# A change to a kernel

A Trainium2 kernel in raw Bass. Each change is traced through the code before it is run; then its result is given, and at the end why.

## The inputs

From the reference program:

~~~python
kernel_name = 'mk_xattn_seq_d2_seqx_r8_e5b3ff'
~~~

The reference program's inputs, by name, type and shape:

~~~text
x: float32 [8, 56, 256]
ctx_2048: float32 [8, 1500, 256]
mask_BxS2_bf1: bool [8, 1500]
L0_xattn_ln1_scale: float32 [256]
L0_xattn_ln1_offset: float32 [256]
L0_xattn_wq1: float32 [256, 2048]
L0_xattn_bq1: float32 [2048]
L0_xattn_wk1: float32 [256, 2048]
L0_xattn_bk1: float32 [2048]
L0_xattn_wv1: float32 [256, 2048]
L0_xattn_bv1: float32 [2048]
L0_xattn_wo1: float32 [2048, 256]
L0_xattn_bo1: float32 [256]
L0_xattn_bias_k1: float32 [1, 1, 16, 128]
L0_xattn_bias_v1: float32 [1, 1, 16, 128]
L0_xattn_ln2_scale: float32 [256]
L0_xattn_ln2_offset: float32 [256]
L0_xattn_wq2: float32 [256, 2048]
L0_xattn_bq2: float32 [2048]
L0_xattn_wk2: float32 [256, 2048]
L0_xattn_bk2: float32 [2048]
L0_xattn_wv2: float32 [256, 2048]
L0_xattn_bv2: float32 [2048]
L0_xattn_wo2: float32 [2048, 256]
L0_xattn_bo2: float32 [256]
L0_xattn_bias_k2: float32 [1, 1, 16, 128]
L0_xattn_bias_v2: float32 [1, 1, 16, 128]
L0_xattn_ln_mlp_scale: float32 [256]
L0_xattn_ln_mlp_offset: float32 [256]
L0_xattn_w_fc1: float32 [256, 1024]
L0_xattn_b_fc1: float32 [1024]
L0_xattn_w_fc2: float32 [1024, 256]
L0_xattn_b_fc2: float32 [256]
L1_xattn_Wq: float32 [256, 256]
L1_xattn_Wk: float32 [256, 256]
L1_xattn_Wv: float32 [256, 256]
L1_xattn_Wo: float32 [256, 256]
L1_xattn_ln_gamma: float32 [256]
L1_xattn_ln_beta: float32 [256]
L1_xattn_gate: float32 [1]
~~~

## The kernel

This version passes the check below. Parts that the changes do not touch are left out, as marked.

~~~python
from contextlib import ExitStack
import concourse.bass as bass
from concourse import mybir
ALU = mybir.AluOpType
ACT = mybir.ActivationFunctionType
F32 = mybir.dt.float32
F16 = mybir.dt.float16
BF16 = mybir.dt.bfloat16
U8 = mybir.dt.uint8
AX_X = mybir.AxisListType.X
B, Q, D, T, H, F = 8, 56, 256, 1500, 16, 1024
P = 128
DC = D // P
NQ = B * Q
R = H * Q
RT = R // P
NT = -(-T // P)
TC = NT * P
LAST = T - (NT - 1) * P
TILES = B * RT
QP = NQ // 4
NB = 3
CW = T // NB
TPB = NT // NB
HPC = 4
WCH = H // HPC
L = 3
KD = 128
KA = D // H
HW = 4
NW = H // HW
WR = HW * Q
# ... lines 33 to 38 stand in the diff
VSLOTS = 30
KSLOTS = 6
UNIT = 2 * D
# ... lines 42 to 45 left out
LAG = 2
MASKED = 1e30
FC = F // P
WINDOWS = [sorted({r // WR for r in (s * P, s * P + P - 1)}) for s in range(RT)]
# ... lines 50 to 65 left out
def build(nc, x_t, ctx_nat, ctx_t, ctx_p, mask, pack, vrows, gate, wq, wk, wv, wo, wkv2, wq2, wo2, w1, w2, scratch, out):
    es = ExitStack()
    with es:
        def sb(name, shape, dt=F32):
            return es.enter_context(nc.sbuf_tensor(name, shape, dt))
        def sem(name):
            return es.enter_context(nc.semaphore(name))
        qc = sb("qc", [P, B, DC * R])
        qs16 = qc[:, :, :].bitcast(F16).rearrange("p b (s c r) -> p b s c r", s=2, c=DC)
# ... lines 75 to 78 left out
        probT_bytes = NT * R * 2 * 2
        core = sb("core", [P, (VSLOTS + KSLOTS) * UNIT // 2 + probT_bytes // 4])
# ... lines 81 to 101 stand in the diff
        at += 2 * TC
        pT = arena[:, at:at + 2 * TC].bitcast(F16).rearrange("p (i j r) -> p i j r", i=2, j=2 * NT)
        at += 2 * TC
        av = arena[:, at:at + 2 * D].bitcast(F16).rearrange("p (i n) -> p i n", i=2)
        hring = prob[:, :, :].rearrange("p i t -> p (i t)")[:, 0:4 * NQ].bitcast(F16)\
# ... lines 107 to 110 left out
        std = sb("std", [P, NQ])
        xT = sb("xT", [P, DC, NQ])
# ... lines 113 to 127 stand in the diff
        epsc = sb("epsc", [P, 2])
        warm = sb("warm", [P, 1])
        mx3 = sb("mx3", [P, 2, 4])
        nmax = sb("nmax", [P, 2, 1])
        sum3 = sb("sum3", [P, 2, 4])
        rsc = sb("rsc", [P, 4, 2])
        ptokc = sb("ptokc", [P, TILES])
# ... lines 135 to 142 left out
        at = 2 * OFF[NW]
# ... lines 144 to 152 left out
        woa = spare[:, 4 * DC * UNIT:6 * DC * UNIT].bitcast(F32).rearrange("p (w e) -> p w e", w=NW)
        kvraw = core[:, 0:DC * UNIT].rearrange("p (c e) -> p c e", c=DC)
        kvg = core[:, DC * UNIT:2 * DC * UNIT].rearrange("p (c e) -> p c e", c=DC)
# ... lines 156 to 160 left out
        vbias = sb("vbias", [WC, NW])
        obias = sb("obias", [P, DC])
        SC = es.enter_context(nc.psum_tensor("SC", [P, 6 * 512], F32))
        S = [SC[:, i * 512:(i + 1) * 512] for i in range(NB)]
        TB = [SC[:, i * 512:(i + 1) * 512] for i in (3, 4)]
        M = SC[:, 5 * 512:6 * 512]
# ... lines 167 to 174 left out
        kv_centred = sem("kv_centred")
# ... lines 176 to 192 left out
        vb_ready = sem("vb_ready")
        ob_mm = sem("ob_mm")
        ob_ready = sem("ob_ready")
# ... lines 196 to 205 left out
        bvd_ready = sem("bvd_ready")
        bvm_ready = sem("bvm_ready")
# ... lines 208 to 240 left out
        exp_done = sem("exp_done")
        sum_ready = sem("sum_ready")
        pv_done = sem("pv_done")
        ph_hi = sem("ph_hi")
        ph_lo = sem("ph_lo")
        pt_full = [sem(f"pt_full{k}") for k in range(2)]
        av_hi = sem("av_hi")
        av_lo = sem("av_lo")
        av_full = [sem(f"av_full{k}") for k in range(2)]
        rinv_ready = sem("rinv_ready")
        scale_ready = sem("scale_ready")
        ptok_done = sem("ptok_done")
        tok_turned = sem("tok_turned")
        tok_moved = sem("tok_moved")
# ... lines 255 to 260 stand in the diff
        ln_step = sem("ln_step")
        ln_step2 = sem("ln_step2")
# ... lines 263 to 266 left out
        ah_mm = sem("ah_mm")
        wo_mm = sem("wo_mm")
# ... lines 269 to 274 left out
        q_hi = sem("q_hi")
        q_lo = sem("q_lo")
        ah_hi = sem("ah_hi")
        ah_lo = sem("ah_lo")
# ... lines 279 to 287 left out
        chunks = []
        W_Q, W_O = [], []
        for l in range(2):
            W_Q.append(len(chunks))
            for n in range(2 * WCH):
# ... lines 293 to 299 stand in the diff
            n = i // 2
            w = chunks[n][0].shape[1] // 2
# ... lines 302 to 307 left out
        SLOT_UNITS = [(0, 1, 2), (3, 4), (5, 6, 7), (8, 9), (10, 11), (), ()]
# ... lines 309 to 331 left out
            return SC[:, 0:T]
        def col(name, c):
# ... lines 334 to 339 stand in the diff
        @block.sync
        def _(sp):
            def weights(lo, hi):
                for n in range(lo, hi):
                    if n >= 4:
                        sp.wait_ge(w_lo, 2 * (n - 3))
                    src = chunks[n][0]
                    sp.dma_start(wring[:, n % 4, 0:src.shape[1]], src).then_inc(w_full[n % 4], 16)
            def piece(l, b, k, natural):
                if l < 2:
                    n = 8 * (B * l + b) + (4 if natural else 0) + k
                    if n >= 4:
                        sp.wait_ge(stage_free, n - 3)
                    if B * l + b > B and not natural:
                        sp.wait_ge(stats_done, 4 * (b - 1) + k + 1)
                else:
                    sp.wait_ge(stage_free, 16 * B + 4 * b + k - 3)
                    if b == 0:
                        sp.wait_ge(stats_done, 4 * (B - 1) + k + 1)
                if natural:
                    src = ctx_nat[b, :, k * JP * D:(k + 1) * JP * D]
                    dst = stage[:, k, :]
                elif l == 2:
                    src = ctx_p[b, :, k * DC * PW:(k + 1) * DC * PW]
                    dst = stage[:, k, :]
                else:
                    w = T * DC // PIECES
                    src = ctx_t[b, :, k * w:(k + 1) * w]
# ... lines 368 to 393 left out
            def loads(g, s):
# ... lines 395 to 401 left out
                if g == 2 * B - 1 and s == 3:
                    sp.wait_ge(pv_done, RT * g)
                    sp.dma_start(kvraw, wkv2.rearrange("p (c e) -> p c e", c=DC)).then_inc(in_kv, 16)
            def turn_keys(g):
                b, k = divmod(g, PIECES)
                sp.wait_ge(m_lo, 3 * g + 3)
                if b >= 2:
                    sp.wait_ge(as_score, RT * (b - 1))
                at = (VSLOTS + 3 * g % KSLOTS) * UNIT
                o = kst[:, b % 2, k * JP:(k + 1) * JP, :, :].rearrange("p j w t -> p (j w) t")
                sp.dma_start_transpose(o, core16[:, at:at + JP * UNIT]).then_inc(kt_full[g % 2], 16)
            def turn_audio(y):
                b, s = divmod(y, RT)
                i = y % 2
                sp.wait_ge(aph_lo, y + 1)
# ... lines 417 to 422 stand in the diff
                token_row(l, 1)
                for x in range(TILES + LAG + 1):
# ... lines 425 to 430 stand in the diff
                        loads(B * l + b, s)
                        if s == 0 and 1 <= b < B - 1:
# ... lines 433 to 443 stand in the diff
            weights(0, 4)
            for k in range(PIECES):
                piece(0, 0, k, False)
            sp.dma_start(tg[:, 0:1], gate.broadcast_to([P, 1])).then_inc(in_gate, 16)
# ... lines 448 to 458 left out
            sp.dma_start(wqa.rearrange("p c w e -> p (c w e)"), wq2).then_inc(in_qo, 16)
            sp.dma_start(woa.rearrange("p w e -> p (w e)"), wo2).then_inc(in_qo, 16)
# ... lines 461 to 473 left out
            for c in range(DC):
                sp.wait_ge(x_ready, 3 * DC + c + 1)
                sp.dma_start(out[:, c, :], xT[:, c, :]).then_inc(out_done, 16)
            sp.wait_ge(out_done, 16 * DC)
        @block.gpsimd
        def _(pool):
            steps = [0]
            def link(ins):
                steps[0] += 1
                ins.then_inc(pool_step, 1)
                pool.wait_ge(pool_step, steps[0])
            nc.gpsimd.memset(one[:, :], 1.0)
            nc.gpsimd.memset(rowbuf[:, 0:R], 0.0)
# ... lines 487 to 492 stand in the diff
            pool.wait_ge(bkd_ready, 1)
            for l in range(2):
                for i in range(2):
                    src = bkd16[:, l, i, :].unsqueeze(2).broadcast_to([P, H, H])
                    ins = nc.gpsimd.affine_select(out=bkm[:, l, i, :, :], in_=src, compare_op=ALU.is_equal, fill=0.0,
                                                  base=0, pattern=[[1, H], [-1, H]], channel_multiplier=0)
                ins.then_inc(const_ready, 1)
            def split(g, natural):
                l, b = divmod(g, B)
                par = g % 2
                if g >= 2:
                    if natural:
                        pool.wait_ge(pv_done, RT * (g - 1))
                    else:
                        pool.wait_ge(score_ready, 3 * RT * (g - 1))
                for k in range(PIECES):
                    pool.wait_ge(stage_full[k], 16 * slot_uses(l, b, natural))
                    if natural:
                        src = stageN[:, k, :, :]
                        hi, lo = (nat[:, par, i, k * JP:(k + 1) * JP, :] for i in range(2))
                    else:
                        w = T * DC // PIECES
                        src = stageT[:, k, :]
# ... lines 516 to 520 left out
            link(nc.gpsimd.affine_select(out=hm8[:, :], in_=hm8[:, :], compare_op=ALU.is_ge, fill=0.0, base=0,
                                         pattern=[[-KA, 2 * HW]], channel_multiplier=1))
            link(nc.gpsimd.affine_select(out=hm8[:, :], in_=hm8[:, :], compare_op=ALU.is_ge, fill=0.0, base=KA - 1,
                                         pattern=[[KA, 2 * HW]], channel_multiplier=-1))
            link(nc.gpsimd.tensor_tensor(hm[:, :], hm8[:, 0:HW], hm8[:, HW:2 * HW], ALU.add))
            nc.gpsimd.tensor_scalar(hms[:, :], hm[:, :], 1.0 / PROB_SCALE, None, ALU.mult).then_inc(const_ready, 1)
            def split_audio(b, k):
                if b == 0:
                    pool.wait_ge(score_ready, 3 * RT * (2 * B - 1))
                else:
                    pool.wait_ge(m_mm, NT * (b - 1) + JP * (k + 1))
# ... lines 532 to 535 left out
                nc.gpsimd.tensor_tensor(lo, stage[:, k, :], hi, ALU.subtract).then_inc(stage_free, 1)
            def spread_queries(b):
                pool.wait_ge(aq_lo, NW)
                if b >= 2:
                    pool.wait_ge(as_score, RT * (b - 1))
                for w in range(NW):
                    for h in range(HW):
                        c0 = OFF[w] + (HW * w + h) * Q - BASE[w]
                        ins = nc.gpsimd.tensor_scalar(qbd[:, b % 2, :, c0:c0 + Q], qhl[:, w, :, b * Q:(b + 1) * Q],
# ... lines 545 to 565 stand in the diff
                if b + 1 < B:
                    pool.wait_ge(pad_ready, 1)
# ... lines 568 to 572 left out
        def _(pe):
            def mm(o, a, c, start, stop, skip=False):
                return nc.tensor.matmul(o, a, c, start=start, stop=stop, skip_group_check=skip)
# ... lines 576 to 597 left out
            def weights_in(n, half=1):
                pe.wait_ge(w_lo, 2 * n + half + 1)
                return w16[:, n % 4, :, :]
            def mm3(o, a, c, start, stop):
                for n, (i, j) in enumerate(PASSES):
                    ins = mm(o, a(i), c(j), start and n == 0, stop and n == 2)
                return ins
# ... lines 605 to 637 left out
            def scores(l, x):
# ... lines 639 to 645 left out
                for c in range(NB):
# ... lines 647 to 650 left out
                    bank = SETS[t % 2][c]
# ... lines 652 to 663 left out
            def weigh(l, x):
# ... lines 665 to 669 left out
                pe.wait_ge(pt_full[i], 16 * (t // 2 + 1))
                if t >= 2:
                    pe.wait_ge(av_lo, t - 1)
                for j in range(NT):
                    w = width(j)
                    for n, (pi, ci) in enumerate(((0, 0), (1, 0), (0, 1))):
                        ins = mm(PV[i][:, 0:D], pT[0:w, i, pi * NT + j, :], nat[0:w, par, ci, j, :],
                                 j == 0 and n == 0, j == NT - 1 and n == 2)
                ins.then_inc(pv_done, 1)
            def attention(l):
# ... lines 680 to 689 stand in the diff
                if j % JP == 0:
                    pe.wait_ge(stage_free, 16 * B + PIECES * b + k + 1)
# ... lines 692 to 695 left out
                if n == NT:
                    pe.wait_ge(m_lo, NT)
                    pe.wait_ge(aq_lo, NW)
# ... lines 699 to 707 left out
            def audio_scores(y):
# ... lines 709 to 715 left out
                for c in range(NB):
                    at = c * 512
                    o = SC[:, at:at + 512].rearrange("p (j t) -> p j t", t=P)
                    n, last = 0, 2 * len(WINDOWS[s]) - 1
# ... lines 720 to 726 left out
            def audio_average(b, w):
# ... lines 728 to 733 left out
                if w == 0:
                    pe.wait_ge(m_lo, NT * (b + 1))
# ... lines 736 to 741 left out
            def audio_attention():
                for y in range(RT * B + 3):
# ... lines 744 to 746 left out
                    if b + 1 < B:
                        for j in SLOT_UNITS[s][0:1]:
                            unit(NT * (b + 1) + j, y)
                    if at_slot(SLOT_WINDOWS, y):
                        audio_average(*at_slot(SLOT_WINDOWS, y))
# ... lines 752 to 805 stand in the diff
                for n in LN_UNITS[at + 1]:
                    unit(n, None)
# ... lines 808 to 861 left out
        def _(act):
# ... lines 863 to 882 left out
            def weights_high(i):
                n = i // 2
                act.wait_ge(w_full[n % 4], 16 * (n // 4 + 1))
                if n >= 4:
                    act.wait_ge(*chunks[n - 4][1])
                raw, hi, _ = split_of(i)
                nc.scalar.activation(hi, raw, ACT.Copy, scale=W_SCALE).then_inc(w_hi, 1)
# ... lines 890 to 918 left out
            def probs_high(t):
                i = t % 2
                act.wait_ge(exp_done, 3 * t + 3)
                if t >= 2:
                    act.wait_ge(pt_full[i], 16 * (t // 2))
                nc.scalar.activation(ph[:, i, 0:T], prob[:, i, 0:T], ACT.Copy, scale=UP).then_inc(ph_hi, 1)
            def average_high(t):
                i = t % 2
                act.wait_ge(pv_done, t + 1)
                act.wait_ge(scale_ready, t + 1)
                if t >= 2:
                    act.wait_ge(av_full[i], 16 * (t // 2))
                nc.scalar.activation(av[:, i, 0:D], PV[i][:, 0:D], ACT.Copy, scale=rsc[:, t % 4, 1:2]).then_inc(av_hi, 1)
            def attention(l):
                for x in range(TILES + LAG + 1):
                    t = TILES * l + x
                    if x > LAG:
                        average_high(t - LAG - 1)
                    if x < TILES:
                        for c in range(NB):
# ... lines 939 to 950 stand in the diff
                if n % JP == 0 and g >= 2:
                    act.wait_ge(kt_full[g % 2], 16 * (g // 2))
                if n >= VSLOTS:
                    act.wait_ge(apv_done, NW * ((n - VSLOTS) // NT + 1))
# ... lines 955 to 961 left out
            def audio_high(y):
# ... lines 963 to 966 left out
                nc.scalar.activation(aph[:, i, 0:T], prob[:, i, 0:T], ACT.Copy, scale=rsc[:, y % 4, 1:2]).then_inc(aph_hi, 1)
# ... lines 968 to 971 left out
            def mask_addend(b, par):
                act.wait_ge(mask_term, 4 * b + 4)
                nc.scalar.activation(maskb[:, par, :], mask8[:, :], ACT.Identity, scale=MASKED,
                                     bias=anym[:, 3:4]).then_inc(mask_ready, 1)
            def audio_attention():
                for y in range(RT * B + 1):
                    b, s = divmod(y, RT)
                    units = SLOT_UNITS[s] if b + 1 < B else ()
                    last = SLOT_UNITS[s - 1][1:] if s > 0 and b + 1 < B else ()
# ... lines 981 to 986 left out
                    for j in units[0:1]:
                        unit_high(NT * (b + 1) + j, y)
                    if s == 5 and b + 1 < B:
# ... lines 990 to 1002 stand in the diff
                        nc.scalar.activation(rstd[:, :], stt[:, 0, :], ACT.Sqrt, scale=W_SCALE ** 2, bias=epsc[:, 1:2])\
                            .then_inc(sd_ready, 1)
                    if l == 1 and h == 4:
                        for c in range(DC):
                            act.wait_ge(kv_centred, c + 1)
# ... lines 1008 to 1015 stand in the diff
            query_projection(0)
# ... lines 1017 to 1019 left out
            query_projection(1)
# ... lines 1021 to 1027 stand in the diff
                if at == 2:
                    table(ACT.Gelu)
# ... lines 1030 to 1035 left out
            for f in range(FC):
# ... lines 1037 to 1039 left out
                nc.scalar.activation(hid[:, f % 2, :], TB[f % 2][:, 0:NQ], ACT.Gelu, scale=1.0 / W_SCALE,
                                     bias=col("b_fc1", f)).then_inc(f1_act, 1)
# ... lines 1042 to 1056 left out
        def _(dve):
            def layer_norm(n, fill=lambda at: None):
# ... lines 1059 to 1069 left out
                for c in range(DC):
                    nc.vector.scalar_tensor_tensor(xc[:, c, :], xc[:, c, :], col(f"ln_scale{n}", c), rs,
                                                   ALU.mult, ALU.mult).then_inc(xn_ready, 1)
                for c in range(DC):
                    dve.wait_ge(h_hi, DC * n + c + 1)
                    nc.vector.scalar_tensor_tensor(hT[:, 1, c, :], xc[:, c, :], col(f"ln_offset{n}", c),
                                                   hT[:, 0, c, :], ALU.add, ALU.subtract).then_inc(h_ready, 1)
                fill(2)
            def weights_low(i):
# ... lines 1079 to 1092 stand in the diff
                        for c in range(DC):
                            n = DC * (H * l + h - 1) + c
                            dve.wait_ge(qp_hi, n + 1)
                            hi, lo = (qs16[:, :, i, c, (h - 1) * Q:h * Q] for i in range(2))
                            nc.vector.scalar_tensor_tensor(
                                lo, QB[n % 4][:, 0:NQ].rearrange("p (b q) -> p b q", b=B), QK_SCALE, hi,
                                ALU.mult, ALU.subtract).then_inc(qp_lo, 1)
                dve.wait_ge(tok_hi, l + 1)
                nc.vector.scalar_tensor_tensor(tok_hl[:, 1, :], M[0:H, 0:NQ], QK_SCALE, tok_hl[:, 0, :],
                                               ALU.mult, ALU.subtract).then_inc(tok_ready, 1)
# ... lines 1103 to 1105 left out
            def average_low(t):
                i = t % 2
                dve.wait_ge(av_hi, t + 1)
                nc.vector.scalar_tensor_tensor(av[:, i, D:2 * D], PV[i][:, 0:D], rsc[:, t % 4, 1:2], av[:, i, 0:D],
                                               ALU.mult, ALU.subtract).then_inc(av_lo, 1)
# ... lines 1111 to 1113 left out
            def context_variance():
# ... lines 1115 to 1118 left out
                ln_link(nc.vector.scalar_tensor_tensor(stt[:, 1, :], stt[:, 1, :], D / 4.0, stt[:, 1, :],
                                                       ALU.mult, ALU.mult), 3)
                nc.vector.tensor_tensor(stt[:, 0, :], stt[:, 0, :], stt[:, 1, :], ALU.add).then_inc(ln_step2, 1)
                dve.wait_ge(ln_step2, 1)
# ... lines 1123 to 1132 stand in the diff
                        dve.wait_ge(sd_ready, 1)
                        nc.vector.reciprocal(rstd[:, :], rstd[:, :]).then_inc(rstd_ready, 1)
                    if l == 1 and h == 0:
                        dve.wait_ge(in_kv, 16)
                        for c in range(DC):
                            nc.vector.tensor_scalar(kvg[:, c, :], kvraw[:, c, :], col("gamma", c), None, ALU.mult)\
                                .then_inc(kv_scaled, 1)
# ... lines 1140 to 1152 stand in the diff
                nc.vector.tensor_reduce(mx3[:, t % 2, c:c + 1], SETS[t % 2][c][:, 0:w], AX_X, ALU.max)\
                    .then_inc(max_part, 1)
            def audio_maximum(y):
# ... lines 1156 to 1161 left out
                nc.vector.tensor_scalar(nmax[:, i, :], mx3[:, i, 0:1], -1.0, None, ALU.mult).then_inc(as_negmax, 1)
# ... lines 1163 to 1215 left out
            def mask_term_of(b):
                dve.wait_ge(mask_sum, b + 1)
                base = 4 * b
# ... lines 1219 to 1228 left out
            def attention(l):
                for x in range(TILES + LAG + 1):
# ... lines 1231 to 1244 left out
                        row_maximum(t)
                    if x > LAG:
# ... lines 1247 to 1254 stand in the diff
                    b, s = divmod(y, RT)
                    units = SLOT_UNITS[s] if b + 1 < B else ()
                    last = SLOT_UNITS[s - 1][1:] if s > 0 and b + 1 < B else ()
# ... lines 1258 to 1285 left out
            def add_output(l):
                if l < 2:
                    dve.wait_ge(wo_mm, H * (l + 1))
# ... lines 1289 to 1291 left out
                for c in range(DC):
# ... lines 1293 to 1296 left out
                    nc.vector.scalar_tensor_tensor(xT[:, c, :], o[:, 0:NQ], sc, xT[:, c, :],
                                                   ALU.mult, ALU.add).then_inc(x_ready, 1)
            dve.wait_ge(in_pack, 32)
            for l in range(2):
                a, c = PACK["bias_k", l], PACK["bk", l]
                ins = nc.vector.tensor_tensor(bkd[:, l, :], pk[:, a:a + H], pk[:, c:c + H], ALU.subtract)
# ... lines 1303 to 1315 stand in the diff
                    v = pk[:, PACK[n, l]:PACK[n, l] + H]
                    ins = nc.vector.tensor_scalar(v, v, W_SCALE, None, ALU.mult)
# ... lines 1318 to 1375 left out
_L0 = "L0_xattn_"
_L1 = "L1_xattn_"
def kernel(**inputs):
# ... lines 1379 to 1390 left out
    def by_model_rows(w):
        return w.reshape(DC, P, WCH, -1).transpose(2, 1, 0, 3).reshape(WCH, P, -1)
    def by_head_rows(w):
# ... lines 1394 to 1399 stand in the diff
        "ctx_nat": np.pad(ctx, ((0, 0), (0, TC - T), (0, 0))).reshape(B, NT, P, D).transpose(0, 2, 1, 3)
        .reshape(B, P, NT * D),
        "ctx_t": ctx.reshape(B, T, DC, P).transpose(0, 3, 2, 1).reshape(B, P, DC * T),
        "ctx_p": np.pad(ctx, ((0, 0), (0, TC - T), (0, 0))).reshape(B, PIECES, PW, DC, P).transpose(0, 4, 1, 3, 2)
# ... lines 1404 to 1411 stand in the diff
        "aw_q": by_rows(np.tile(a[_L1 + "Wq"].T.reshape(D, NW, 1, WC), (1, 1, 2, 1)).reshape(D, NW * P)),
        "aw_o": np.tile(a[_L1 + "Wo"].T.reshape(NW, 1, WC, D), (1, 2, 1, 1)).transpose(1, 2, 0, 3).reshape(P, NW * D),
        "wk0": by_head_rows(a[_L0 + "wk1"].T), "wk1": by_head_rows(a[_L0 + "wk2"].T),
# ... lines 1415 to 1421 left out
    for name, v in arrays.items():
        v = np.ascontiguousarray(v)
        feed[f"in_{name}_dram"] = v
        args[name] = nc.dram_tensor(f"in_{name}_dram", v.shape, mybir.dt.from_np(v.dtype), kind="ExternalInput").ap()
    out = nc.dram_tensor("out_0_dram", (P, DC, NQ), F32, kind="ExternalOutput").ap()
    args["scratch"] = nc.dram_tensor("scratch_dram", (B * R,), F32).ap()
# ... lines 1428 to 1433 left out
~~~

## The check

Each version is built for the chip and then run in the instruction-level simulator with its race detector on. The run must end, and the outputs must be finite and agree with the reference within bounds. A version can fail by a data race, a semaphore race, a deadlock, NaN or inf, wrong values, a read of memory that it has not written, or a refusal by the build. The simulator fills memory that was never written with NaN and refuses most reads of bytes that still belong to an earlier tile.

## Change 1, to the kernel above

~~~diff
--- before.py
+++ after.py
@@ -33,6 +33,9 @@
 WC = HW * KA
 W_SCALE = 64.0
 TOK_SCALE = 16.0
+TOK_ROWS = (0, 32, 64)
+HEADS_AHEAD = 4
+HEADS_IN_TAIL = 3
 PIECES = 4
 JP = NT // PIECES
 PW = JP * P
@@ -81,21 +84,26 @@
         core16 = core[:, :].bitcast(F16)
         nat = core16[:, 0:2 * 2 * NT * D].rearrange("p (i s j d) -> p i s j d", i=2, s=2, j=NT)
         arena = core[:, (VSLOTS + KSLOTS) * UNIT // 2:]
-        at = VSLOTS * UNIT // 2
+        at = 2 * NT * UNIT // 2
+        stats = core[:, at:at + B * NT * 6].rearrange("p (b j n) -> p b j n", b=B, j=NT)
+        at += B * NT * 6
+        bvm = core[:, at:at + H * P // 2].bitcast(F16).rearrange("p (h k) -> p h k", h=H)
+        at += H * P // 2
         bkm = core[:, at:at + 2 * 2 * H * H // 2].bitcast(F16).rearrange("p (l i h g) -> p l i h g", l=2, i=2, h=H)
         at += 2 * 2 * H * H // 2
-        vr = core[0:H, at:at + 2 * 2 * P].rearrange("p (l i k) -> p l i k", l=2, i=2)
+        vr = core[:, at:at + 2 * 2 * P].rearrange("p (l i k) -> p l i k", l=2, i=2)
         at += 2 * 2 * P
-        bvd = core[0:H, at:at + 2 * P].rearrange("p (l k) -> p l k", l=2)
-        at = 2 * NT * UNIT // 2
-        stats = core[:, at:at + B * NT * 6].rearrange("p (b j n) -> p b j n", b=B, j=NT)
+        bvd = core[:, at:at + 2 * P].rearrange("p (l k) -> p l k", l=2)
+        at += 2 * P
+        bvd16 = core[:, at:at + P].bitcast(F16).rearrange("p (l k) -> p l k", l=2)
+        at += P
+        assert at <= (VSLOTS + KSLOTS) * UNIT // 2
         probT = arena.bitcast(F16).rearrange("p (x r) -> p x r", x=2 * NT)
         prob = sb("prob", [P, 2, T + 4])
         WSL = DC * HPC * P
         at = 4 * WSL
         wring = arena[:, 0:at].rearrange("p (k n) -> p k n", k=4)
         w16 = arena[:, at:2 * at].bitcast(F16).rearrange("p (k s n) -> p k s n", k=4, s=2)
-        bvm = arena[0:H, 2 * at:2 * at + H * P].bitcast(F16).rearrange("p (s h k) -> p s h k", s=2, h=H)
         hT = arena[:, 2 * at:2 * at + DC * NQ].bitcast(F16).rearrange("p (s c n) -> p s c n", s=2, c=DC)
         at = 4 * WSL
         ph = arena[:, at:at + 2 * TC].bitcast(F16).rearrange("p (i n) -> p i n", i=2)
@@ -113,15 +121,15 @@
         pk = sb("pk", [P, NPACK])
         bkd = sb("bkd", [P, 2, H])
         bkd16 = sb("bkd16", [P, 2, 2, H], F16)
-        bvd16 = vr[:, 0, :, :].rearrange("p i k -> p (i k)").bitcast(F16).rearrange("p (l s k) -> p l s k", l=2, s=2)
         small = sb("small", [P, 4 * NQ])
         tok_hl = small[0:H, 0:NQ].bitcast(F16).rearrange("p (s n) -> p s n", s=2)
         rowbuf = sb("rowbuf", [P, 2 * R])
         tokrow = rowbuf[:, 0:R].bitcast(F16).rearrange("p (i r) -> p i r", i=2)
         maskb = rowbuf[:, 0:T].bitcast(BF16).rearrange("p (i t) -> p i t", i=2)
-        ptok = small[0:H, NQ:2 * NQ]
+        ptok = small[:, NQ:2 * NQ]
         tokT = small[0:TILES, 2 * NQ:2 * NQ + P]
-        ptok_hl = tok_hl
+        ptok16 = small[:, 3 * NQ:3 * NQ + NQ // 2].bitcast(F16)
+        onehot = sb("onehot", [P, H], F16)
         ident = sb("ident", [P, P])
         dmean = sb("dmean", [P, P])
         one = sb("one", [P, 1], F16)
@@ -255,6 +263,7 @@
         tok_out = sem("tok_out")
         tok_in = sem("tok_in")
         ptok_hi = sem("ptok_hi")
+        ptok_pad = sem("ptok_pad")
         ptok_ready = sem("ptok_ready")
         tok_hi = sem("tok_hi")
         stats_done = sem("stats_done")
@@ -293,7 +302,8 @@
                 chunks.append(((wq, wk)[n % 2][l][n // 2], (qp_mm, DC * (H * l + HPC * (n // 2 + 1)))))
             W_O.append(len(chunks))
             for n in range(2 * WCH):
-                chunks.append(((wv, wo)[n % 2][l][n // 2], (wo_mm, H * l + HPC * (n // 2 + 1))))
+                chunks.append(((wv, wo)[n % 2][l][n // 2], ((ah_mm, H * l + HPC * (n // 2) + 1),
+                                                               (wo_mm, H * l + HPC * (n // 2 + 1)))[n % 2]))
         W_M = len(chunks)
         chunks += [((w1, w2)[n % 2][n // 2], ((f1_mm, f2_mm)[n % 2], 4 * (n // 2 + 1))) for n in range(4)]
         def split_of(i):
@@ -334,6 +344,8 @@
             a = PACK[name] + c
             return pk[:, a:a + 1]
         SETS = ((S[0], S[1], S[2]), (TB[0], TB[1], M))
+        def head_bank(h):
+            return (S[0], S[1], S[2], TB[1], M)[h % (HEADS_AHEAD + 1)]
         def width(c):
             return LAST if c == NT - 1 else P
         block = es.enter_context(nc.Block())
@@ -417,6 +429,14 @@
                 if b > 0:
                     sp.wait_ge(apv_done, NW * (b - 1) + LAST_WINDOW[s] + 1)
                 sp.dma_start_transpose(probT[:, :, s * P:(s + 1) * P], aph[:, i, :]).then_inc(apt_full[i], 16)
+            def token_probs(l):
+                sp.wait_ge(tok_moved, l + 1)
+                sp.dma_start(scratch.rearrange("(t p) -> t p", t=TILES), tokT).then_inc(tok_out, 16)
+                sp.wait_ge(tok_out, 16 * (l + 1))
+                sp.wait_ge(ptok_pad, 1)
+                for r in TOK_ROWS:
+                    sp.dma_start(ptok[r:r + H, :].rearrange("p (b q) -> p b q", b=B),
+                                 scratch.rearrange("(b h q) -> h b q", b=B, h=H)).then_inc(tok_in, 16)
             def attention(l):
                 t0 = TILES * l
                 token_row(l, 0)
@@ -425,6 +445,8 @@
                     b, s = divmod(x, RT)
                     if 1 <= x <= TILES:
                         turn_probs(t0 + x - 1)
+                    if x == TILES + LAG:
+                        token_probs(l)
                     if x > LAG:
                         turn_average(t0 + x - LAG - 1)
                     if x < TILES:
@@ -433,11 +455,6 @@
                             token_row(l, b + 1)
                         if x < 4:
                             weights(W_O[l] + x, W_O[l] + x + 1)
-                sp.wait_ge(tok_moved, l + 1)
-                sp.dma_start(scratch.rearrange("(t p) -> t p", t=TILES), tokT).then_inc(tok_out, 16)
-                sp.wait_ge(tok_out, 16 * (l + 1))
-                sp.dma_start(ptok.rearrange("p (b q) -> p b q", b=B),
-                             scratch.rearrange("(b h q) -> h b q", b=B, h=H)).then_inc(tok_in, 16)
             sp.dma_start(xT[:, :, :], x_t).then_inc(in_x, 16)
             sp.dma_start(pk[:, :], pack).then_inc(in_pack, 16)
             sp.dma_start(vr[:, :, :, :], vrows).then_inc(in_pack, 16)
@@ -487,6 +504,11 @@
             nc.gpsimd.memset(epsc[:, 0:1], EPS)
             nc.gpsimd.memset(epsc[:, 1:2], EPS * W_SCALE ** 2)
             nc.gpsimd.memset(dmean[:, :], 1.0 / D)
+            nc.gpsimd.memset(ptok, 0.0).then_inc(ptok_pad, 1)
+            link(nc.gpsimd.memset(onehot[:, :], 0.0))
+            for r in TOK_ROWS:
+                link(nc.gpsimd.affine_select(out=onehot[:, :], in_=onehot[:, :], compare_op=ALU.not_equal, fill=1.0, base=-r,
+                                             pattern=[[-1, H]], channel_multiplier=1))
             link(nc.gpsimd.memset(ident[:, :], 0.0))
             nc.gpsimd.affine_select(out=ident[:, :], in_=ident[:, :], compare_op=ALU.not_equal, fill=1.0, base=0,
                                     pattern=[[-1, P]], channel_multiplier=1).then_inc(const_ready, 1)
@@ -545,21 +567,20 @@
                                                       hm[:, h:h + 1], None, ALU.mult)
                 ins.then_inc(qbd_ready, 1)
             def spread_values(l):
-                pool.wait_ge(pv_done, TILES * (l + 1))
                 pool.wait_ge(bvd_ready, 1)
-                for i in range(2):
-                    src = bvd16[:, l, i, :].unsqueeze(1).broadcast_to([H, H, P])
-                    ins = nc.gpsimd.affine_select(out=bvm[:, i, :, :], in_=src, compare_op=ALU.is_equal, fill=0.0,
-                                                  base=0, pattern=[[-1, H], [0, P]], channel_multiplier=1)
-                ins.then_inc(bvm_ready, 1)
+                if l > 0:
+                    pool.wait_ge(ah_mm, H * l)
+                nc.gpsimd.tensor_tensor(bvm[:, :, :], bvd16[:, l, :].unsqueeze(1).broadcast_to([P, H, P]),
+                                        onehot[:, :].unsqueeze(2).broadcast_to([P, H, P]), ALU.mult).then_inc(bvm_ready, 1)
             for g in range(2 * B):
                 split(g, False)
                 split(g, True)
-                if g == B:
+                if g == 0:
                     spread_values(0)
+                if g == B + 1:
+                    spread_values(1)
             for k in range(PIECES):
                 split_audio(0, k)
-            spread_values(1)
             for k in range(PIECES):
                 split_audio(1, k)
             for b in range(B):
@@ -680,10 +701,13 @@
                 for x in range(TILES + LAG):
                     if x < TILES:
                         scores(l, x)
+                    if x == TILES + LAG - 1:
+                        pe.wait_ge(ptok_done, TILES * (l + 1))
+                        nc.tensor.transpose(TB[0][0:TILES, 0:P], ptokc[:, :], ident[:, :]).then_inc(tok_turned, 1)
+                        for h in range(HEADS_IN_TAIL):
+                            head(l, h)
                     if x >= LAG:
                         weigh(l, x - LAG)
-                pe.wait_ge(ptok_done, TILES * (l + 1))
-                nc.tensor.transpose(S[0][0:TILES, 0:P], ptokc[:, :], ident[:, :]).then_inc(tok_turned, 1)
             def unit(n, y):
                 b, j = divmod(n, NT)
                 k = j // JP
@@ -752,54 +776,64 @@
                     if b + 1 < B:
                         for j in SLOT_UNITS[s][1:]:
                             unit(NT * (b + 1) + j, y)
+            def head(l, h):
+                last = RT * (B - 1) + ((h + 1) * Q - 1) // P
+                for i in range(2):
+                    pe.wait_ge(av_full[i], 16 * ((TILES * l + last + 2 - i) // 2))
+                if h == 0:
+                    pe.wait_ge(exp_done, 3 * TILES * (l + 1))
+                if h > HEADS_AHEAD:
+                    pe.wait_ge(ah_lo, H * l + h - HEADS_AHEAD)
+                j = h % HPC
+                o = head_bank(h)[:, 0:NQ]
+                for c in range(DC):
+                    w = weights_in(W_O[l] + h // HPC * 2, c).rearrange("p s (c n) -> p s c n", c=DC)
+                    mm3(o, lambda i: w[:, i, c, j * KD:(j + 1) * KD], lambda i: qs16[:, :, i, c, h * Q:(h + 1) * Q],
+                        c == 0, False)
             def output_projection(l):
-                for i in range(2):
-                    pe.wait_ge(av_full[i], 16 * (TILES // 2) * (l + 1))
-                def head(h):
-                    n = H * l + h
-                    if n >= 2:
-                        pe.wait_ge(ah_lo, n - 1)
-                    j = h % HPC
-                    o = TB[h % 2][:, 0:NQ]
-                    for c in range(DC):
-                        w = weights_in(W_O[l] + h // HPC * 2, c).rearrange("p s (c n) -> p s c n", c=DC)
-                        mm3(o, lambda i: w[:, i, c, j * KD:(j + 1) * KD], lambda i: qs16[:, :, i, c, h * Q:(h + 1) * Q],
-                            c == 0, False)
+                def token_value(h):
                     if h == 0:
                         pe.wait_ge(bvm_ready, l + 1)
                         pe.wait_ge(ptok_ready, l + 1)
-                    mm3(o, lambda i: bvm[:, i, h, :], lambda i: ptok_hl[:, i, :], False, True).then_inc(ah_mm, 1)
+                    mm(head_bank(h)[:, 0:NQ], bvm[:, h, :], ptok16, False, True).then_inc(ah_mm, 1)
                 def out(h):
                     w = weights_in(W_O[l] + h // HPC * 2 + 1).rearrange("p s (j n) -> p s j n", j=HPC)
                     pe.wait_ge(ah_lo, H * l + h + 1)
+                    if h == 0:
+                        pe.wait_ge(av_lo, TILES * (l + 1))
                     for c in range(DC):
                         ins = mm3(PV[c][:, 0:NQ], lambda i: w[:, i, h % HPC, c * P:(c + 1) * P],
                                   lambda i: hring[:, h % 4, i, :], h == 0, h == H - 1)
                     ins.then_inc(wo_mm, 1)
-                head(0)
-                head(1)
+                for h in range(HEADS_IN_TAIL, HEADS_AHEAD):
+                    head(l, h)
+                token_value(0)
                 for h in range(H):
-                    if h + 2 < H:
-                        head(h + 2)
+                    if h + HEADS_AHEAD < H:
+                        head(l, h + HEADS_AHEAD)
+                    if h + 1 < H:
+                        token_value(h + 1)
                     out(h)
                     if l == 1 and h == 0:
                         pe.wait_ge(in_kv, 16)
                         pe.wait_ge(kv_scaled, DC)
+                        pe.wait_ge(tok_moved, l + 1)
                         for c in range(DC):
-                            ins = mm(S[1], dmean[:, :], kvg[:, c, :], c == 0, c == DC - 1)
+                            ins = mm(TB[0], dmean[:, :], kvg[:, c, :], c == 0, c == DC - 1)
                         ins.then_inc(kv_mean, 1)
                     if l == 1 and h == H - 2:
                         pe.wait_ge(in_qo, 32)
+                        pe.wait_ge(kv_centred, DC)
                         for w in range(NW):
                             for c in range(DC):
-                                ins = mm(M[0:WC, w:w + 1], kvraw[:, c, w * WC:(w + 1) * WC], col("beta", c),
+                                ins = mm(TB[0][0:WC, w:w + 1], kvraw[:, c, w * WC:(w + 1) * WC], col("beta", c),
                                          c == 0, c == DC - 1)
                         ins.then_inc(vb_mm, 1)
                     if l == 1 and h == H - 1:
                         pe.wait_ge(vb_ready, 1)
                         for m in range(DC):
                             for w in range(NW):
-                                ins = mm(S[0][:, m:m + 1], woa[0:WC, w, m * P:(m + 1) * P], vbias[:, w:w + 1],
+                                ins = mm(TB[0][:, m:m + 1], woa[0:WC, w, m * P:(m + 1) * P], vbias[:, w:w + 1],
                                          w == 0, w == NW - 1)
                         ins.then_inc(ob_mm, 1)
             def ln_units(at):
@@ -939,12 +973,15 @@
                             exponentiate(l, t, c)
                         probs_high(t)
                     if x == TILES:
+                        act.wait_ge(pt_full[0], 16 * (TILES // 2) * (l + 1))
                         for i in range(2):
-                            act.wait_ge(pt_full[i], 16 * (TILES // 2) * (l + 1))
-                        for i in range(4):
                             weights_high(2 * W_O[l] + i)
-                act.wait_ge(tok_turned, l + 1)
-                nc.scalar.activation(tokT, S[0][0:TILES, 0:P], ACT.Copy).then_inc(tok_moved, 1)
+                    if x == TILES + LAG - 1:
+                        act.wait_ge(tok_turned, l + 1)
+                        nc.scalar.activation(tokT, TB[0][0:TILES, 0:P], ACT.Copy).then_inc(tok_moved, 1)
+                        act.wait_ge(pt_full[1], 16 * (TILES // 2) * (l + 1))
+                        for i in range(2, 6):
+                            weights_high(2 * W_O[l] + i)
             def unit_high(n, y):
                 g = n // JP
                 act.wait_ge(m_mm, n + 1)
@@ -990,13 +1027,13 @@
                         mask_row(b + 1, (b + 1) % 2)
                         mask_addend(b + 1, (b + 1) % 2)
             def output_projection(l):
-                act.wait_ge(tok_in, 16 * (l + 1))
-                nc.scalar.activation(ptok_hl[:, 0, :], ptok, ACT.Copy, scale=TOK_SCALE).then_inc(ptok_hi, 1)
+                act.wait_ge(tok_in, 48 * (l + 1))
+                nc.scalar.activation(ptok16, ptok, ACT.Copy, scale=TOK_SCALE).then_inc(ptok_hi, 1)
                 for h in range(H):
                     act.wait_ge(ah_mm, H * l + h + 1)
                     if h >= 4:
                         act.wait_ge(wo_mm, H * l + h - 3)
-                    nc.scalar.activation(hring[:, h % 4, 0, :], TB[h % 2][:, 0:NQ], ACT.Identity,
+                    nc.scalar.activation(hring[:, h % 4, 0, :], head_bank(h)[:, 0:NQ], ACT.Identity,
                                          bias=col(("bv", l), h)).then_inc(ah_hi, 1)
                     if l == 1 and h == 2:
                         act.wait_ge(ln_step, 4)
@@ -1008,8 +1045,9 @@
                             nc.scalar.activation(wkv[:, 0, c, :], kvg[:, c, :], ACT.Copy, scale=W_SCALE).then_inc(kv_hi, 1)
                     if l == 1 and h == H - 1:
                         act.wait_ge(vb_mm, 1)
-                        nc.scalar.activation(vbias[:, :], M[0:WC, 0:NW], ACT.Copy).then_inc(vb_ready, 1)
-                    weights_high(2 * W_O[l] + h + 4)
+                        nc.scalar.activation(vbias[:, :], TB[0][0:WC, 0:NW], ACT.Copy).then_inc(vb_ready, 1)
+                    if h + 6 < 4 * WCH + 4:
+                        weights_high(2 * W_O[l] + h + 6)
             act.wait_ge(in_pack, 32)
             layer_norm(0, lambda at: [weights_high(2 * W_Q[0] + i) for i in range(4) if at == 0])
             act.wait_ge(bq_scaled, 1)
@@ -1021,7 +1059,7 @@
             attention(1)
             output_projection(1)
             act.wait_ge(ob_mm, 1)
-            nc.scalar.activation(obias[:, :], S[0][:, 0:DC], ACT.Copy).then_inc(ob_ready, 1)
+            nc.scalar.activation(obias[:, :], TB[0][:, 0:DC], ACT.Copy).then_inc(ob_ready, 1)
             for n in LN_UNITS[0]:
                 unit_high(n, None)
             def ln_units(at):
@@ -1079,14 +1117,14 @@
                 dve.wait_ge(w_hi, i + 1)
                 raw, hi, lo = split_of(i)
                 nc.vector.scalar_tensor_tensor(lo, raw, W_SCALE, hi, ALU.mult, ALU.subtract).then_inc(w_lo, 1)
-            def head_low(h, ready, n, bias, done):
+            def head_low(h, bank, ready, n, bias, done):
                 dve.wait_ge(ready, n)
-                nc.vector.scalar_tensor_tensor(hring[:, h % 4, 1, :], TB[h % 2][:, 0:NQ], bias, hring[:, h % 4, 0, :],
+                nc.vector.scalar_tensor_tensor(hring[:, h % 4, 1, :], bank[:, 0:NQ], bias, hring[:, h % 4, 0, :],
                                                ALU.add, ALU.subtract).then_inc(done, 1)
             def query_projection(l):
                 for h in range(H + 1):
                     if h < H:
-                        head_low(h, q_hi, H * l + h + 1, col(("bq", l), h), q_lo)
+                        head_low(h, TB[h % 2], q_hi, H * l + h + 1, col(("bq", l), h), q_lo)
                     if h + 4 < 4 * WCH:
                         weights_low(2 * W_Q[l] + h + 4)
                     if h > 0:
@@ -1123,10 +1161,11 @@
                 ln_link(nc.vector.tensor_scalar(stt[:, 0, :], stt[:, 0, :], 1.0 / D, None, ALU.mult), 4)
             def output_projection(l):
                 dve.wait_ge(ptok_hi, l + 1)
-                nc.vector.scalar_tensor_tensor(ptok_hl[:, 1, :], ptok, TOK_SCALE, ptok_hl[:, 0, :],
+                r = TOK_ROWS[2]
+                nc.vector.scalar_tensor_tensor(ptok16[r:r + H, :], ptok[r:r + H, :], TOK_SCALE, ptok16[r:r + H, :],
                                                ALU.mult, ALU.subtract).then_inc(ptok_ready, 1)
                 for h in range(H):
-                    head_low(h, ah_hi, H * l + h + 1, col(("bv", l), h), ah_lo)
+                    head_low(h, head_bank(h), ah_hi, H * l + h + 1, col(("bv", l), h), ah_lo)
                     if l == 1 and h == 1:
                         context_variance()
                     if l == 1 and h == 3:
@@ -1140,13 +1179,14 @@
                     if l == 1 and h == 2:
                         dve.wait_ge(kv_mean, 1)
                         for c in range(DC):
-                            nc.vector.tensor_tensor(kvg[:, c, :], kvg[:, c, :], S[1], ALU.subtract).then_inc(kv_centred, 1)
+                            nc.vector.tensor_tensor(kvg[:, c, :], kvg[:, c, :], TB[0], ALU.subtract).then_inc(kv_centred, 1)
                     if l == 1 and h == 5:
                         for c in range(DC):
                             dve.wait_ge(kv_hi, c + 1)
                             nc.vector.scalar_tensor_tensor(wkv[:, 1, c, :], kvg[:, c, :], W_SCALE, wkv[:, 0, c, :],
                                                            ALU.mult, ALU.subtract).then_inc(kv_lo, 1)
-                    weights_low(2 * W_O[l] + h + 4)
+                    if h + 6 < 4 * WCH + 4:
+                        weights_low(2 * W_O[l] + h + 6)
             def maximum(t, c):
                 w = CW + 1 if c == NB - 1 else CW
                 dve.wait_ge(score_ready, 3 * t + c + 1)
@@ -1247,8 +1287,8 @@
                         average_low(t - LAG - 1)
                     if x < TILES and s >= 3 and B - 1 <= g < 2 * B - 1:
                         context_stats(g - B + 1, s - 3)
-                    if x == TILES:
-                        for i in range(4):
+                    if x >= TILES and x < TILES + LAG:
+                        for i in ((0, 1), (2, 3, 4, 5))[x - TILES]:
                             weights_low(2 * W_O[l] + i)
             def audio_attention():
                 for y in range(RT * B + 4):
@@ -1303,13 +1343,14 @@
             nc.vector.tensor_tensor(bvd[:, :, :], vr[:, :, 0, :], vr[:, :, 1, :], ALU.subtract).then_inc(bd_step, 1)
             dve.wait_ge(bd_step, 1)
             nc.vector.tensor_scalar(bkd16[:, :, 0, :], bkd[:, :, :], W_SCALE, None, ALU.mult)
-            nc.vector.tensor_scalar(bvd16[:, :, 0, :], bvd[:, :, :], W_SCALE / TOK_SCALE, None, ALU.mult)\
+            nc.vector.tensor_scalar(bvd16[:, :, :], bvd[:, :, :], W_SCALE / TOK_SCALE, None, ALU.mult)\
                 .then_inc(bd_step, 1)
             dve.wait_ge(bd_step, 2)
             nc.vector.scalar_tensor_tensor(bkd16[:, :, 1, :], bkd[:, :, :], W_SCALE, bkd16[:, :, 0, :],
                                            ALU.mult, ALU.subtract).then_inc(bkd_ready, 1)
-            nc.vector.scalar_tensor_tensor(bvd16[:, :, 1, :], bvd[:, :, :], W_SCALE / TOK_SCALE, bvd16[:, :, 0, :],
-                                           ALU.mult, ALU.subtract).then_inc(bvd_ready, 1)
+            r = TOK_ROWS[1]
+            nc.vector.scalar_tensor_tensor(bvd16[r:r + H, :, :], bvd[r:r + H, :, :], W_SCALE / TOK_SCALE,
+                                           bvd16[r:r + H, :, :], ALU.mult, ALU.subtract).then_inc(bvd_ready, 1)
             layer_norm(0, lambda at: [weights_low(2 * W_Q[0] + i) for i in range(4) if at == 0])
             for l in range(2):
                 for n in ("bq", "bv"):
@@ -1394,6 +1435,11 @@
         return w.reshape(WCH, HPC, -1, D).transpose(0, 2, 1, 3).reshape(WCH, w.shape[0] // H, -1)
     def by_rows(w):
         return w.reshape(DC, P, -1).transpose(1, 0, 2).reshape(P, -1)
+    def in_rows(v):
+        rows = np.zeros((P,) + v.shape[1:], v.dtype)
+        for r in TOK_ROWS:
+            rows[r:r + H] = v
+        return rows
     ctx = a["ctx_2048"]
     arrays = {
         "x_t": a["x"].reshape(NQ, DC, P).transpose(2, 1, 0),
@@ -1404,8 +1450,8 @@
         .reshape(B, P, PIECES * DC * PW),
         "mask": a["mask_BxS2_bf1"].reshape(B, T).view(np.uint8),
         "pack": np.concatenate(cols, axis=1),
-        "vrows": np.stack([np.stack([a[_L0 + n + l].reshape(H, P) for n in ("bias_v", "bv")], axis=1)
-                           for l in ("1", "2")], axis=1),
+        "vrows": in_rows(np.stack([np.stack([a[_L0 + n + l].reshape(H, P) for n in ("bias_v", "bv")], axis=1)
+                                   for l in ("1", "2")], axis=1)),
         "gate": a[_L1 + "gate"].reshape(1, 1),
         "wq0": by_model_rows(a[_L0 + "wq1"]), "wq1": by_model_rows(a[_L0 + "wq2"]),
         "aw_kv": by_rows(np.concatenate([a[_L1 + "Wv"].T, a[_L1 + "Wk"].T], axis=1)),
~~~

### Trace

**1. The hunks in order.**
- Constants: `TOK_ROWS`, `HEADS_AHEAD = 4`, `HEADS_IN_TAIL = 3`.
- `core`: stats, bvm, bkm, vr, bvd and bvd16 are laid out after `nat`; bvm leaves `arena`.
- `ptok`, `ptok16` and `onehot` now cover 128 partitions; semaphore `ptok_pad` is new.
- The release of wv chunks moves from `wo_mm` to `ah_mm`.
- `head_bank` rotates S0, S1, S2, TB1, M.
- SP: `token_probs` runs inside the loop at x = 58, with three loads.
- Pool: memset of `ptok`, building of `onehot`, a new `spread_values` at g = 0 and g = 9.
- PE: the transpose goes to TB0, heads 0..2 come before the last `weigh`, and one matmul serves each token value. kv_mean, vb and ob move to TB0.
- ACT and DVE: weight splits come earlier, `tok_in` is awaited at 48, and the banks follow.
- Host: `in_rows`.

**2. Space in `core`, in fp32 columns.** `nat` ends at 6144. Stats add 8·12·6 = 576, giving 6720. bvm adds 1024, giving 7744; bkm adds 512, giving 8256. vr adds 512, giving 8768; bvd adds 256, giving 9024; bvd16 adds 128, giving 9152. The limit is 36·512/2 = 9216, so `assert at <=` holds. None of the printed `nat`, `kvraw` (0..1024) or `kvg` (1024..2048) reaches 6144.

**3. The arithmetic of one matmul.** Rows 0, 32 and 64 of bvd16 hold hi, lo, hi, because only `r = TOK_ROWS[1]` is reduced to the residue. ptok16 holds hi, hi, lo. The contraction gives hi·hi + lo·hi + hi·lo, the same three terms as a split product. `onehot` is 1 where p = r + h. For p in 16..31, p − h is at least 1 and p − 32 is negative, so no stray ones arise. All rows of vr are loaded, with zeros from `in_rows` of shape [128, 2, 2, 128], matching `vr`. ptok rows outside the three groups come from the memset.

**4. Is anything in ptok or ptok16 unwritten or unordered?** SP runs `sp.wait_ge(ptok_pad, 1)` before its loads, and ACT waits for `tok_in` 48·(l+1), which is three full DMAs per layer. The memset therefore precedes ACT's read transitively. ptok16 lies at columns 1344..1568 of 1792, while tokT ends at 896 + 128 = 1024. The DVE residue waits for `ptok_hi`, and both inputs start at partition 64, one quadrant. In layer 1, ACT's overwrite follows `ah_mm` 16, which it already awaited. Users of `small` other than these and `tok_hl` (columns 0..448), if any, are in lines left out.

**5. bvd16 and bvm.** The residue on rows 32..47 follows `dve.wait_ge(bd_step, 2)`. Pool reads after `bvd_ready`, and each `link` waits for the onehot step before. Pool writes bvm for layer 1 after `ah_mm` 16. Could this wait lock up? At g = 9, `split(9, True)` has already needed `pv_done` 56. What output projection 0 needs from Pool, such as bvm_ready 1, given at g = 0, comes before this wait, so the cycle does not close.

**6. `av_full` waits in `head`.** h = 0: last = 49, giving 25 even and 25 odd tiles. h = 2: last = 50, giving 26 and 25. h = 15: last = 55, giving 28 and 28. Can a later DMA fill an earlier count? `average_high(t)` waits for `av_full[i]` at 16·(t//2) before rewriting `av`, and the next DMA of that parity follows, so one is in flight per semaphore. The Trainium skill's page on DMA engines asks for exactly this separation.

**7. PSUM in the tail.** At x = 57 head 0 waits for `exp_done` 3·56·(l+1), so every score bank has been read. The transpose to TB0 comes earlier, after `ptok_done` 56; tile 55 used TB0, TB1 and M, and its token probability logically follows its exponentials, though the defining lines are left out. Heads 0..4 use five different banks. Head 5 reuses S0 and waits for `ah_lo` 1; head 15 waits for 11, and head 10 was the last user of S0. Each open group has its own bank, so no start flag clears another's bits. PV is rewritten by `out(0)` only after `av_lo` 56·(l+1).

**8. Weights over `arena`.** ph[0] is 4096..5632, ph[1] is 5632..7168, and pT[0] starts at 7168. Slot 0 of w16 is 4096..5120, inside ph[0]; waiting only for `pt_full[0]` at x = 56 suffices. Slots 1 and 2 (5120..7168) follow `pt_full[1]`. Slot 3 (7168..8192) overlies pT[0]; its split i = 6 follows `ah_mm` 1, after `weigh` in PE order, and matmuls complete in order.

**9. Early release of wv chunks.** Chunk 0 is released at `ah_mm` 1: heads 0..3 were issued before `token_value(0)`. Chunk 2 is released at 5: head 7 precedes `token_value(4)`. Chunk 6 is released at 13: head 15 precedes `token_value(12)`. Every reader is finished.

**10. Deadlock search.** ACT at h = 4 splits i = 10 and waits for `wo_mm` 4; PE's out(3) needs `ah_lo` 4 and chunk 1, both available. Head 8 needs i = 8 and 9, split at h = 2 and 3. At the tail, PE head 0 needs i = 0 and 1, split at x = 56. At x = 57 ACT waits for `tok_turned`, PE for `ptok_done` 56, and DVE waits for w_hi of i = 2. This is a cycle only if DVE gives tile 55's `ptok_done` at x = 58; those lines are left out. SP at x = 58 waits for `tok_moved`, given at ACT x = 57, so `turn_average` follows.

**11. Side work now in TB0.** kv_mean waits for `tok_moved` 2. vb waits for `kv_centred` 2, after DVE's reads, and ob waits for `vb_ready`, after ACT's read. The last reader is ACT's `obias` copy. Does a following `unit` write TB0 without `ob_ready`? The unit's bank and its waits are left out, so this remains open but unproved.

**12. Weighing.** Layout, counts, partition groups, bank rotation and chunk releases all close on printed lines. The residual risks are the unit after the `obias` read and the place of the last `ptok_done`. The riskiest new access is w16 slot 0 written over ph[0] while tile 55 is still in flight, closed by `act.wait_ge(pt_full[0], 16 * (TILES // 2) * (l + 1))`. The forecast is a pass; failing that, a race on TB0 is the likeliest.

Verdict before the run: it passes the check (chance of passing: 69 in 100).

### Result

The version passed the check. It also gave the right result on a Trainium2 chip.

## Why change 1 passed

A near version deadlocked:

~~~text
DeadlockException: Deadlock detected!
simulate(): machine quiescent with 28 timeline(s) still parked — deadlock:
  core 0 I-13618: parked on SemWait { wait: SyncWait { sync_type: semaphore, id: 209, ant_name: Some("ah_mm"), wait_mode: sem_ge_imm, wait_value: Some(2), wait_reg: None }, receive_overhead_ns: 8 }
  core 0 I-16566: parked on SemWait { wait: SyncWait { sync_type: semaphore, id: 219, ant_name: Some("ah_hi"), wait_mode: sem_ge_imm, wait_value: Some(2), wait_reg: None }, receive_overhead_ns: 7 }
[cut]
~~~

From that version to this one:

~~~diff
--- before.py
+++ after.py
@@ -303,5 +303,6 @@
             W_O.append(len(chunks))
             for n in range(2 * WCH):
-                chunks.append(((wv, wo)[n % 2][l][n // 2], (wo_mm, H * l + HPC * (n // 2 + 1))))
+                chunks.append(((wv, wo)[n % 2][l][n // 2], ((ah_mm, H * l + HPC * (n // 2) + 1),
+                                                               (wo_mm, H * l + HPC * (n // 2 + 1)))[n % 2]))
         W_M = len(chunks)
         chunks += [((w1, w2)[n % 2][n // 2], ((f1_mm, f2_mm)[n % 2], 4 * (n // 2 + 1))) for n in range(4)]
@@ -980,5 +981,5 @@
                         nc.scalar.activation(tokT, TB[0][0:TILES, 0:P], ACT.Copy).then_inc(tok_moved, 1)
                         act.wait_ge(pt_full[1], 16 * (TILES // 2) * (l + 1))
-                        for i in range(2, 4):
+                        for i in range(2, 6):
                             weights_high(2 * W_O[l] + i)
             def unit_high(n, y):
@@ -1046,5 +1047,6 @@
                         act.wait_ge(vb_mm, 1)
                         nc.scalar.activation(vbias[:, :], TB[0][0:WC, 0:NW], ACT.Copy).then_inc(vb_ready, 1)
-                    weights_high(2 * W_O[l] + h + 4)
+                    if h + 6 < 4 * WCH + 4:
+                        weights_high(2 * W_O[l] + h + 6)
             act.wait_ge(in_pack, 32)
             layer_norm(0, lambda at: [weights_high(2 * W_Q[0] + i) for i in range(4) if at == 0])
@@ -1184,5 +1186,6 @@
                             nc.vector.scalar_tensor_tensor(wkv[:, 1, c, :], kvg[:, c, :], W_SCALE, wkv[:, 0, c, :],
                                                            ALU.mult, ALU.subtract).then_inc(kv_lo, 1)
-                    weights_low(2 * W_O[l] + h + 4)
+                    if h + 6 < 4 * WCH + 4:
+                        weights_low(2 * W_O[l] + h + 6)
             def maximum(t, c):
                 w = CW + 1 if c == NB - 1 else CW
@@ -1286,5 +1289,5 @@
                         context_stats(g - B + 1, s - 3)
                     if x >= TILES and x < TILES + LAG:
-                        for i in range(2 * (x - TILES), 2 * (x - TILES) + 2):
+                        for i in ((0, 1), (2, 3, 4, 5))[x - TILES]:
                             weights_low(2 * W_O[l] + i)
             def audio_attention():
~~~

The place most easily broken is the weight supply for running four heads ahead. PE issues `head(l, h + HEADS_AHEAD)` before `token_value(h + 1)`. At h = 0, head 4 reads chunk 2 of the output weights, splits i = 4 and 5, before `ah_mm` can reach 2.

In the near version ACT split only i = 0..3 in the tail, then one per head (`h + 4`). Split 5 came after `act.wait_ge(ah_mm, H * l + h + 1)` at h = 1, which is `ah_mm` 2. PE held that increment behind head 4, which needed split 5: a cycle. The message shows waits on `ah_mm` 2 and `ah_hi` 2, which fit ACT and DVE at h = 1 of layer 0; PE's own wait is cut, so its part is read from the code.

`for i in range(2, 6)` in ACT, with `(2, 3, 4, 5)` in DVE, supplies both halves first. The shift to `h + 6` brings split 8 to h = 2, where it waits for chunk 0's release. Under the old `wo_mm` 4 that would need out(3), hence `ah_lo` 4, hence ACT's h = 3: another cycle (not run). The release at `ah_mm` 1 avoids it, and is safe because heads 0..3 precede `token_value(0)` on PE. The rule is the code's own: in-order queues and semaphore counts.

The trace in hindsight. The forecast was right. Steps 9 and 10 came closest to the deciding place: step 9 recounts correctly (`ah_mm` 1, 5, 13), and step 10 checks head 8 against splits 8 and 9 and `wo_mm` 4 at h = 4. Step 10 left out head 4, which needs splits 4 and 5 before `token_value(1)`; that is where the near version stopped. It also did not say that split 8 at h = 2 depends on the new early release. Steps 7, 10 and 11 rested partly on left-out lines. The pass settles, for the simulator, that the last `ptok_done` does not close a cycle at x = 57 and that no race on TB0 follows the `obias` read; the chip run gave the right result.

To carry over. When a change makes one engine issue work several heads ahead, list for the first head that crosses into a new weight chunk each split it needs, and check that every split, and the buffer release before it, comes ahead of any wait on a result queued behind that head.
